# A change to a kernel

A Trainium2 kernel in raw Bass. Each change is traced through the code before it is run; then its result is given, and at the end why.

## The inputs

The reference program's inputs, by name, type and shape:

~~~text
x: float32 [128, 64, 384]
adj: float32 [128, 64, 64]
L0_gnn_Wl: float32 [2, 384, 384]
L0_gnn_bl: float32 [2, 384]
L0_gnn_Ws: float32 [2, 384, 384]
L0_gnn_bs: float32 [2, 384]
L0_gnn_Wr: float32 [2, 384, 384]
L0_gnn_br: float32 [2, 384]
L0_gnn_ln_w: float32 [2, 384]
L0_gnn_ln_b: float32 [2, 384]
L1_gnn_W_left: float32 [2, 384, 384]
L1_gnn_W_right: float32 [2, 384, 384]
L1_gnn_W_lin: float32 [2, 384, 384]
L1_gnn_b_lin: float32 [2, 384]
L1_gnn_ln_a: float32 [2, 384]
L1_gnn_ln_b: float32 [2, 384]
L2_gnn_Wq: float32 [384, 384]
L2_gnn_Wk: float32 [384, 384]
L2_gnn_Wv: float32 [384, 384]
L2_gnn_bv: float32 [384]
L2_gnn_Wo: float32 [384, 384]
L2_gnn_bo: float32 [384]
L3_gnn_Wq: float32 [384, 384]
L3_gnn_bq: float32 [384]
L3_gnn_Wk: float32 [384, 384]
L3_gnn_bk: float32 [384]
L3_gnn_Wv: float32 [384, 384]
L3_gnn_bv: float32 [384]
L3_gnn_beta: float32 []
~~~

## The kernel

This version passes the check below. Parts that the changes do not touch are left out, as marked.

~~~python
from contextlib import ExitStack
import concourse.bass as bass
from concourse import mybir
F32 = mybir.dt.float32
F32R = mybir.dt.float32r
ALU = mybir.AluOpType
ACT = mybir.ActivationFunctionType
AX = mybir.AxisListType
P = 128
S = 64
D = 384
KC = D // P
T = 4
R = T * P
GRAPHS = R // S
H = 12
HD = D // H
HP = P // HD
# ... lines 19 to 21 left out
RING = 4
# ... lines 23 to 35 left out
    def after(self, ins):
        self.eng.wait_ge(self.sem, self.mark(ins))
# ... lines 38 to 46 left out
def split_weights(sh, eng, part, first, end):
    for k in range(first, end):
        if part == "hi":
            eng.wait_ge(sh.w_in[k % 2], 16 * (k // 2 + 1))
            eng.tensor_copy(sh.whi[SLOT[k]][:, :, :], sh.stage[k % 2][:, :, :]).then_inc(sh.whi_done, 1)
        else:
            eng.wait_ge(sh.whi_done, k + 1)
            eng.tensor_tensor(sh.wlo[SLOT[k]][:, :, :], sh.stage[k % 2][:, :, :], sh.whi[SLOT[k]][:, :, :],
                              ALU.subtract).then_inc(sh.w_ready, 1)
# ... lines 56 to 60 left out
def rows_pass(nc, sh, groups, layer, first_weight, x_in, x_out, adj_d, adjt_d, vec_d):
# ... lines 62 to 71 left out
    def weights_of_slot(i, s):
        if not (isinstance(i, int) and i == 0):
            return 0, 0
        first = weight_from + at_start + 2 * s
        return min(first, weight_end), min(first + 2, weight_end)
    with ExitStack() as ctx:
        tag = f"l{layer}_"
        def sb(name, shape, dt=F32):
            return ctx.enter_context(nc.sbuf_tensor(tag + name, shape, dt))
        def sem(name):
            return ctx.enter_context(nc.semaphore(tag + name))
        vec = sb("vec", [P, 2, nvec, D])
        x = [sb(f"x{a}", [P, T, D]) for a in "ab"]
        z = [sb(f"z{a}", [P, T, D]) for a in "ab"]
        RW = R + S if soft else R
        hf = sb("hf", [P, KC, RW])
        hhi = sb("hhi", [P, KC, RW], F32R)
        hlo = sb("hlo", [P, KC, RW], F32R)
# ... lines 90 to 96 left out
            adjt = [sb(f"adjt{a}", [P, GRAPHS, S]) for a in "ab"]
            mask = [sb(f"mask{a}", [P, GRAPHS, S]) for a in "ab"]
            dmask = [sb(f"dmask{a}", [P, T, S]) for a in "ab"]
        else:
            val = sb("val", [P, T, DV])
            adjt = [sb(f"adjt{a}", [P, T, S]) for a in "ab"]
            mask = [sb(f"mask{a}", [P, 2, T, S]) for a in "ab"]
            adjn = [sb(f"adjn{a}", [P, T, S]) for a in "ab"]
# ... lines 105 to 111 left out
        ring = [ctx.enter_context(nc.psum_tensor(f"{tag}ring{k}", [P, 512], F32)) for k in range(RING)]
        scores = [ctx.enter_context(nc.psum_tensor(f"{tag}scores{k}", [P, 512], F32)) for k in range(2)]
# ... lines 114 to 118 left out
        x_loaded = [sem(f"x_loaded{a}") for a in "ab"]
        adj_loaded = [sem(f"adj_loaded{a}") for a in "ab"]
        stored = [sem(f"stored{a}") for a in "ab"]
        cleared = sem("cleared")
        t_done = sem("t_done")
# ... lines 124 to 127 left out
        lo_done = sem("lo_done")
# ... lines 129 to 134 left out
        v_evac = sem("v_evac")
# ... lines 136 to 150 left out
        x_used = sem("x_used")
# ... lines 152 to 157 left out
        def _(sync):
            def load_x(a, g, half):
                tiles = slice(T // 2 * half, T // 2 * (half + 1))
                sync.dma_start(x[a][:, tiles, :], x_in[g][:, tiles, :]).then_inc(x_loaded[a], 16)
            def load_adj(a, g):
                for b in range(2):
                    half = slice(S * b, S * b + S)
                    sync.dma_start(adjt[a][half, :, :], adjt_d[g] if soft else adjt_d[b][g]).then_inc(adj_loaded[a], 16)
                    if not soft:
                        sync.dma_start(adjn[a][half, :, :], adj_d[b][g]).then_inc(adj_loaded[a], 16)
# ... lines 168 to 310 left out
        def _(act):
# ... lines 312 to 332 left out
            def final_apply(g, a):
                act.wait_ge(fb_done, g + 1)
                for t in range(T):
                    ins = nc.scalar.activation(z[a][:, t, :], z[a][:, t, :], ACT.Identity, scale=FR[:, t:t + 1],
                                               bias=FB[:, t:t + 1])
                ins.then_inc(y_done, 1)
# ... lines 339 to 384 left out
        def _(dve):
# ... lines 386 to 388 left out
            def high_parts(n):
                for c in range(KC):
                    dve.wait_ge(f_done, KC * n + c + 1)
                    dve.wait_ge(lo_done, KC * n)
                    dve.wait_ge(v_done, NPROJ * n)
                    nc.vector.tensor_copy(hhi[:, c, :], hf[:, c, :]).then_inc(hi_done, 1)
            def values_out(n, l, ks, bank):
# ... lines 396 to 407 left out
            def maxima(n):
                dve.wait_ge(u_done, n + 1)
                dve.wait_ge(e_done, n)
                mx_step.begin(n)
                mx_step.after(nc.vector.tensor_reduce(NMX, scores[0][:, 0:T * S].rearrange("p (t j) -> p t j", t=T), AX.X,
                                                      ALU.max))
                nc.vector.tensor_scalar(NMX, NMX, -scale, None, ALU.mult).then_inc(mx_done, 1)
# ... lines 415 to 476 left out
            def final_stats(n, g, a):
                nc.vector.memset(small[:, 15, :], 0.0)
                for t in range(T):
                    ins = nc.vector.bn_aggr(faggr[:, t, :], fstats[:, t, :])
                fsteps.after(ins)
                nc.vector.tensor_scalar(FV, faggr[:, :, 1], 1e-5, None, ALU.add).then_inc(fv_ready, 1)
            def final_apply(n, g, a):
# ... lines 484 to 566 left out
        def _(pool):
            steps = Steps(pool, pool_steps, 4 * T + (4 if soft else 0))
            def low_parts(n):
                for c in range(KC):
                    pool.wait_ge(hi_done, KC * n + c + 1)
                    pool.wait_ge(v_done, NPROJ * n)
                    nc.gpsimd.tensor_tensor(hlo[:, c, :], hf[:, c, :], hhi[:, c, :], ALU.subtract).then_inc(lo_done, 1)
            def tri(k):
                return sh.tri[:, k:k + 1, :].broadcast_to([P, T, S])
            def final_power(g):
                pool.wait_ge(y_done, g)
                pool.wait_ge(fv_ready, g + 1)
                nc.gpsimd.tensor_tensor(FR, FV, sh.power[:, 0, :], ALU.pow).then_inc(fpow_done, 1)
# ... lines 580 to 638 left out
def first_pass(nc, sh, groups, xt_in, x_in, x_out, adjt_d, vec_d, row_d, col_d):
    iters = groups // 2
    passes = 4 * iters
    RW = R + S
# ... lines 643 to 652 left out
    with ExitStack() as ctx:
        tag = "l0_"
        def sb(name, shape, dt=F32):
            return ctx.enter_context(nc.sbuf_tensor(tag + name, shape, dt))
        def sem(name):
            return ctx.enter_context(nc.semaphore(tag + name))
        def bank(name):
            return ctx.enter_context(nc.psum_tensor(tag + name, [P, 512], F32))
# ... lines 661 to 665 left out
        zf = [sb(f"zf{a}", [P, T, D]) for a in "ab"]
        hf = sb("hf", [P, KC, RW])
        hhi = sb("hhi", [P, KC, RW], F32R)
        hlo = sb("hlo", [P, KC, RW], F32R)
# ... lines 670 to 675 left out
        adjt = [sb(f"adjt{a}", [P, GRAPHS, S]) for a in "ab"]
        mask = [sb(f"mask{a}", [P, GRAPHS, S]) for a in "ab"]
        dmask = [sb(f"dmask{a}", [P, T, S]) for a in "ab"]
# ... lines 679 to 683 left out
        ring = [bank(f"ring{k}") for k in range(RING)]
# ... lines 685 to 691 left out
        x_loaded = sem("x_loaded")
        adj_loaded = [sem(f"adj_loaded{a}") for a in "ab"]
        stored = [sem(f"stored{a}") for a in "ab"]
        cleared = sem("cleared")
        t_done = sem("t_done")
        f_done = sem("f_done")
        hi_done = sem("hi_done")
        lo_done = sem("lo_done")
# ... lines 700 to 704 left out
        v_evac = sem("v_evac")
# ... lines 706 to 719 left out
        x_used = sem("x_used")
# ... lines 721 to 726 left out
        def _(sync):
            def load_xt(g):
                sync.dma_start(hf[:, :, :], xt_in[g]).then_inc(xt_loaded, 16)
            def load_adj(g):
                for b in range(2):
                    half = slice(S * b, S * b + S)
                    sync.dma_start(adjt[g % 2][half, :, :], adjt_d[g]).then_inc(adj_loaded[g % 2], 16)
            def load_x(g):
                sync.dma_start(x[:, :, :], x_in[g]).then_inc(x_loaded, 16)
# ... lines 736 to 782 left out
        def _(pe):
            def scores(n):
# ... lines 785 to 796 left out
            def value(n, k):
# ... lines 798 to 801 left out
                for j, (hh, ww, c) in enumerate(terms):
                    if k == 0 and j < KC:
                        pe.wait_ge(hi_done, KC * n + c + 1)
                    if k == 0 and hh is hlo:
                        pe.wait_ge(lo_done, KC * n + c + 1)
# ... lines 807 to 809 left out
            def turn_rows(n, c, bank):
# ... lines 811 to 813 left out
                mm.then_inc(t_done, 1)
# ... lines 815 to 821 left out
            def context(n):
                pe.wait_ge(d_done, n + 1)
                pe.wait_ge(v_evac, NROW * (n + 1))
# ... lines 825 to 830 left out
            def slot(n):
                z_next = n + 1 < passes and not from_x(n + 1)
                for k in range(2 * T):
                    if n in (0, 2) and k % T == 0:
                        pe.wait_ge(sh.w_ready, 3 * (n // 2) + k // T + 1)
                    if k >= RING:
                        pe.wait_ge(v_evac, NROW * n + k - RING + 1)
                    elif k < 2 and not from_x(n):
                        pe.wait_ge(f_done, KC * turned(n) + k + 2)
                    else:
                        pe.wait_ge(v_evac, NROW * n - T + k + 1 if n else 0)
                    value(n, k)
                turn_e(n)
                if n in (0, 2):
                    pe.wait_ge(sh.w_ready, 3 * (n // 2) + 3)
# ... lines 846 to 852 left out
                if z_next:
                    for c in (1, 2):
                        pe.wait_ge(v_evac, NROW * n + T + c)
# ... lines 856 to 866 left out
        def _(act):
# ... lines 868 to 876 left out
            def apply(n):
                act.wait_ge(ab_done, n + 1)
                if from_x(n):
                    act.wait_ge(t_done, KC * (2 * (n // 4) + n % 4))
# ... lines 881 to 887 left out
            def diagonal_values(n):
                for t in range(T):
                    act.wait_ge(v_done, NPROJ * n + T + t + 1)
                    act.wait_ge(c_evac, T * n)
                    nc.scalar.activation(vdiag[:, t, 0:D], ring[t][:, 0:D], ACT.Copy).then_inc(vd_evac, 1)
            def rows(n):
                act.wait_ge(u_done, n)
                act.wait_ge(lo_done, KC * n)
                for c, b in enumerate((3, 0, 1)):
                    act.wait_ge(t_done, KC * turned(n) + c + 1)
# ... lines 898 to 901 left out
            def high_parts(n):
                if from_x(n):
                    act.wait_ge(xt_loaded, 16 * (group(n) + 1))
                else:
                    act.wait_ge(f_done, KC * (turned(n) + 1))
                act.wait_ge(v_done, NPROJ * n)
                for c in range(KC):
                    nc.scalar.activation(hhi[:, c, :], hf[:, c, :], ACT.Copy).then_inc(hi_done, 1)
            def final_apply(g):
                act.wait_ge(fb_done, g + 1)
                z = zf[g % 2]
                for t in range(T):
                    ins = nc.scalar.activation(z[:, t, :], z[:, t, :], ACT.Identity, scale=FR[:, t:t + 1],
                                               bias=FB[:, t:t + 1])
                ins.then_inc(y_done, 1)
# ... lines 917 to 934 left out
        def _(dve):
            steps = Steps(dve, dve_steps, 0)
            steps.begin(0)
            def context_out(n):
                dve.wait_ge(z0_done, T * n)
                for t in range(T):
                    dve.wait_ge(c_done, T * n + t + 1)
                    dve.wait_ge(vd_done, T * n + t + 1)
                    nc.vector.scalar_tensor_tensor(craw[:, t, :], vdiag[:, t, :], DIAG[:, t:t + 1],
                                                   cbank[t % 2][:, 0:DV], ALU.mult, ALU.add).then_inc(c_evac, 1)
            def maxima(n):
                dve.wait_ge(u_done, n + 1)
                dve.wait_ge(e_done, n)
                steps.after(nc.vector.tensor_reduce(NMX, uu[:, 0:T * S].rearrange("p (t j) -> p t j", t=T), AX.X, ALU.max))
                nc.vector.tensor_scalar(NMX, NMX, -scale, None, ALU.mult).then_inc(mx_done, 1)
            def variance(n):
# ... lines 951 to 961 left out
                nc.vector.tensor_scalar(VAR, VAR, 1e-12, None, ALU.add).then_inc(v_ready, 1)
            def scale_shift(n):
                dve.wait_ge(pow_done, n + 1)
                steps.after(nc.vector.tensor_tensor(AA, RSTD, REC, ALU.mult))
                nc.vector.scalar_tensor_tensor(BB, aggr[:, :, 0], -1.0, AA, ALU.mult, ALU.mult).then_inc(ab_done, 1)
            def values_out(n, ks):
                for k in ks:
# ... lines 969 to 975 left out
                    ins.then_inc(v_evac, 1)
# ... lines 977 to 981 left out
            def deltas(n):
# ... lines 983 to 985 left out
                nc.vector.tensor_tensor(dt_[:, :, :].rearrange("p g i -> p (g i)"), et[:, :],
                                        mask[n % 2][:, :, :].rearrange("p g i -> p (g i)"), ALU.mult).then_inc(d_done, 1)
            def final_sum(g, half):
                z = zf[g % 2]
                if half == 0:
                    dve.wait_ge(z_done, T * (g + 1))
                    dve.wait_ge(x_loaded, 16 * (g + 1))
# ... lines 993 to 998 left out
                if half:
                    ins.then_inc(x_used, 1)
            def final_variance(g):
                dve.wait_ge(x_used, g + 1)
# ... lines 1003 to 1006 left out
                nc.vector.tensor_scalar(FV, faggr[:, :, 1], 1e-5, None, ALU.add).then_inc(fv_ready, 1)
            def final_shift(g):
                dve.wait_ge(fpow_done, g + 1)
                nc.vector.scalar_tensor_tensor(FB, faggr[:, :, 0], -1.0, FR, ALU.mult, ALU.mult).then_inc(fb_done, 1)
# ... lines 1011 to 1049 left out
        def _(pool):
            steps = Steps(pool, pool_steps, 0)
            steps.begin(0)
            def low_parts(n):
                for c in range(KC):
                    pool.wait_ge(hi_done, KC * n + c + 1)
                    nc.gpsimd.tensor_tensor(hlo[:, c, :], hf[:, c, :], hhi[:, c, :], ALU.subtract).then_inc(lo_done, 1)
# ... lines 1057 to 1076 left out
            def gain_shift(n):
# ... lines 1078 to 1082 left out
                for t in range(T):
                    pool.wait_ge(pool_steps, gained[t])
                    nc.gpsimd.tensor_tensor(z[:, t, :], z[:, t, :], rowvec[:, 1, :], ALU.add).then_inc(z_done, 1)
# ... lines 1086 to 1090 left out
            def final_power(g):
                pool.wait_ge(fv_ready, g + 1)
                nc.gpsimd.tensor_tensor(FR, FV, sh.power[:, 0, :], ALU.pow).then_inc(fpow_done, 1)
# ... lines 1094 to 1118 left out
def heads_pass(nc, sh, groups, x_ins, x_outs, adj_d, rowvec_d, colvec_d, beta_d):
    slots = 2 * groups
    scales = (float(D) ** -0.5, float(HD) ** -0.5)
    UNITS = KC * T // 2
    HO = HD + 1
    def project(n):
        return 0 <= n < groups
    def weight(n, k):
        return SLOT[(12 if project(n) else 16) + k]
    def weights_of_slot(n):
        return min(15 + 2 * n, 19), min(17 + 2 * n, 19)
    with ExitStack() as ctx:
        def sb(name, shape, dt=F32):
            return ctx.enter_context(nc.sbuf_tensor("h_" + name, shape, dt))
        def sem(name):
            return ctx.enter_context(nc.semaphore("h_" + name))
        def bank(name):
            return ctx.enter_context(nc.psum_tensor("h_" + name, [P, 512], F32))
        rowvec = sb("rowvec", [P, 3, D])
        colvec = sb("colvec", [P, 2, KC])
        beta = sb("beta", [P, 1])
        x = [sb(f"x{a}", [P, T, D]) for a in "ab"]
        z = [sb(f"z{a}", [P, T, D]) for a in "ab"]
        hhi = sb("hhi", [P, KC, R], F32R)
        hlo = sb("hlo", [P, KC, R], F32R)
# ... lines 1144 to 1154 stand in the diff
        small = sb("small", [P, 3, T])
        stats = sb("stats", [P, T, 6])
        aggr = sb("aggr", [P, T, 2])
        o = sb("o", [P, T, D])
        ohi = sb("ohi", [P, T, KC, P], F32R)
        olo = sb("olo", [P, T, KC, P], F32R)
        ring = [bank(f"ring{k}") for k in range(2)]
        scores = [bank(f"scores{k}") for k in range(2)]
# ... lines 1163 to 1169 stand in the diff
        x_loaded = [sem(f"x_loaded{a}") for a in "ab"]
        adj_loaded = [sem(f"adj_loaded{a}") for a in "ab"]
        stored = [sem(f"stored{a}") for a in "ab"]
        cleared = sem("cleared")
        t_done = sem("t_done")
        hi_done = sem("hi_done")
        lo_done = sem("lo_done")
        qk_done = sem("qk_done")
        qk_evac = sem("qk_evac")
        v_done = sem("v_done")
        v_evac = sem("v_evac")
        s_done = sem("s_done")
        s_evac = sem("s_evac")
        mx_done = sem("mx_done")
        sub_done = sem("sub_done")
        exp_done = sem("exp_done")
        pt_done = sem("pt_done")
        pt_evac = sem("pt_evac")
        o_done = sem("o_done")
        n_done = sem("n_done")
        ot_done = sem("ot_done")
        ohi_done = sem("ohi_done")
        olo_done = sem("olo_done")
        w_done = sem("w_done")
        w_evac = sem("w_evac")
        x_used = sem("x_used")
# ... lines 1196 to 1198 left out
        y_done = sem("y_done")
        dve_steps = sem("dve_steps")
# ... lines 1201 to 1211 stand in the diff
                        .then_inc(adj_loaded[n % 2], 16)
# ... lines 1213 to 1250 stand in the diff
                    mm.then_inc(t_done, 1)
            def query_key(n, k):
# ... lines 1253 to 1262 stand in the diff
                    for j, (ww, hh) in enumerate(((sh.whi[w], hhi), (sh.whi[w], hlo), (sh.wlo[w], hhi))):
                        mm = nc.tensor.matmul(ring[k % 2][:, :], ww[:, c, m * P:(m + 1) * P], hh[:, c, :],
                                              start=(c == 0 and j == 0), stop=(c == KC - 1 and j == 2))
                mm.then_inc(qk_done, 1)
            def row_major(hi, lo, w, out):
                terms = [(hh(c), ww[:, c, :]) for hh, ww in ((hi, sh.whi[w]), (hi, sh.wlo[w]), (lo, sh.whi[w]))
                         for c in range(KC)]
                for j, (lhs, rhs) in enumerate(terms):
# ... lines 1271 to 1279 stand in the diff
                pe.wait_ge(s_evac, UNITS * n + 2 * c)
                for g in range(GRAPHS):
                    p0, t = S * (g % 2), g // 2
                    mm = nc.tensor.matmul(scores[t // 2][p0:p0 + S, t % 2 * HP * S:(t % 2 + 1) * HP * S],
                                          q[:, c, g * S:(g + 1) * S], keys[:, c, g, :, :].rearrange("p h j -> p (h j)"),
# ... lines 1285 to 1298 stand in the diff
                                                 prob[:, m // 2, t, m % 2 * 2:m % 2 * 2 + 2, :].rearrange("p h j -> p (h j)"),
                                                 sh.ident[:, :])
                    mm.then_inc(pt_done, 1)
# ... lines 1302 to 1311 stand in the diff
                        mm = nc.tensor.matmul(ot[t % 2][rows, 2 * m * HO:2 * (m + 1) * HO], probt[t % 2][:, m, rows],
                                              val[:, 2 * t + b, m, :, :].rearrange("p h f -> p (h f)"),
                                              start=True, stop=True)
                mm.then_inc(o_done, 1)
            def outputs_turned(n, ts):
                for t in ts:
                    pe.wait_ge(n_done, T * n + t + 1)
                    pe.wait_ge(pt_evac, 2 * T * (n + 1))
                    for c in range(KC):
                        mm = nc.tensor.transpose(output_banks[t][:, c * P:(c + 1) * P], o[:, t, c * P:(c + 1) * P],
                                                 sh.ident[:, :])
# ... lines 1323 to 1390 stand in the diff
                for c in range(KC):
                    act.wait_ge(t_done, KC * n + c + 1)
                    act.wait_ge(v_done, T * n)
                    nc.scalar.activation(hhi[:, c, :], row_banks[c][:, :], ACT.Copy).then_inc(hi_done, 1)
            def query_key(n, k):
# ... lines 1396 to 1398 left out
                if k % 2 == 0:
                    parts = [(slice(0, P), q[:, c, :], ring[0][:, :])]
                else:
                    parts = [(part, keys[part, c, :, h, :], ring[1][part, :].rearrange("p (g j) -> p g j", j=S))
                             for h in range(HP) for part in [slice(HD * h, HD * h + HD)]]
                for part, out, src in parts:
                    if project(n):
                        ins = nc.scalar.activation(out, src, ACT.Copy)
                    else:
                        ins = nc.scalar.activation(out, src, ACT.Identity, bias=colvec[part, k % 2, c:c + 1])
                ins.then_inc(qk_evac, 1)
# ... lines 1410 to 1416 stand in the diff
                    act.wait_ge(ot_done, T * n + t + 1)
                    act.wait_ge(w_done, T * n)
                    nc.scalar.activation(ohi[:, t, :, :].rearrange("p c j -> p (c j)"), output_banks[t][:, 0:D], ACT.Copy)\
                        .then_inc(ohi_done, 1)
            def probs_out(n, t):
                act.wait_ge(o_done, max(T * n + t - 1, 0))
                for half in range(2):
                    act.wait_ge(pt_done, 2 * (T * n + t) + half + 1)
                    nc.scalar.activation(probt[t % 2][:, PAIRS // 2 * half:PAIRS // 2 * (half + 1), :]
                                         .rearrange("p m i -> p (m i)"), pt[half][:, 0:PAIRS // 2 * P], ACT.Copy)\
                        .then_inc(pt_evac, 1)
            def final_apply(n):
                act.wait_ge(fb_done, n + 1)
                for t in range(T):
                    ins = nc.scalar.activation(z[n % 2][:, t, :], z[n % 2][:, t, :], ACT.Identity, scale=FR[:, t:t + 1],
                                               bias=FB[:, t:t + 1])
# ... lines 1433 to 1466 stand in the diff
            steps = Steps(dve, dve_steps, 0)
            steps.begin(0)
            def low_parts(n):
                for c in range(KC):
                    dve.wait_ge(hi_done, KC * n + c + 1)
                    nc.vector.tensor_tensor(hlo[:, c, :], row_banks[c][:, :], hhi[:, c, :], ALU.subtract).then_inc(lo_done, 1)
            def maxima(n, k):
# ... lines 1474 to 1480 stand in the diff
                        prob[:, c, 2 * u + t, :, :],
                        scores[u][:, t * HP * S:(t + 1) * HP * S].rearrange("p (h j) -> p h j", h=HP), scales[n // groups],
                        adjp[n % 2][:, 2 * u + t:2 * u + t + 1, :].broadcast_to([P, HP, S]), ALU.mult, ALU.add)
                ins.then_inc(s_evac, 1)
                dve.wait_ge(s_evac, UNITS * n + k + 1)
                if project(n):
                    nc.vector.tensor_reduce(amx[n % 2][:, c, ts, :].rearrange("p t h -> p (t h)"), row, AX.X, ALU.max,
                                            apply_absolute_value=True)
                nc.vector.tensor_reduce(mx[:, c, ts, :].rearrange("p t h -> p (t h)"), row, AX.X, ALU.max)\
# ... lines 1490 to 1496 stand in the diff
                for b in range(2):
                    rows = slice(S * b, S * b + S)
                    for p in range(2):
                        ins = nc.vector.tensor_tensor(val[S * p:S * p + S, 2 * t + b, :, p, 0:HD], src[rows, :, p, :],
                                                      bias[rows, :, p, :], ALU.add)
                ins.then_inc(v_evac, 1)
            def additive_mask(n):
# ... lines 1504 to 1512 stand in the diff
                if project(n):
                    dve.wait_ge(ot_done, max(T * (n - 1) + t + 1, 0))
# ... lines 1515 to 1518 left out
                steps.after(nc.vector.reciprocal(rec[:, t, :], out[:, :, HD]))
                if project(n):
                    recs = rec[:, t, :].rearrange("p (c h) -> p c h", c=KC)
                    steps.after(nc.vector.scalar_tensor_tensor(recs, amx[n % 2][:, :, t, :], 0.0, recs, ALU.is_gt, ALU.mult))
                nc.vector.tensor_tensor(dst.rearrange("p (h f) -> p h f", f=HD), out[:, :, 0:HD],
                                        rec[:, t, :].unsqueeze(2).broadcast_to([P, H, HD]), ALU.mult).then_inc(n_done, 1)
            def outputs_low(n, ts):
                for t in ts:
                    dve.wait_ge(ohi_done, T * n + t + 1)
# ... lines 1528 to 1542 stand in the diff
                for t in range(T):
                    ins = nc.vector.bn_aggr(aggr[:, t, :], stats[:, t, :])
                steps.after(ins)
                dve.wait_ge(y_done, n)
                nc.vector.tensor_scalar(FV, aggr[:, :, 1], 1e-5, None, ALU.add).then_inc(fv_ready, 1)
            def final_shift(n):
                dve.wait_ge(fpow_done, n + 1)
                nc.vector.scalar_tensor_tensor(FB, aggr[:, :, 0], -1.0, FR, ALU.mult, ALU.mult).then_inc(fb_done, 1)
# ... lines 1551 to 1557 left out
            low_parts(0)
# ... lines 1559 to 1606 stand in the diff
        @block.gpsimd
        def _(pool):
# ... lines 1609 to 1620 stand in the diff
                        ins = nc.gpsimd.tensor_tensor(z[n % 2][:, t, :], x[n % 2][:, t, :], rowvec[:, 1, :], ALU.add)
# ... lines 1622 to 1652 stand in the diff
    sh = Shared()
    def sb(name, shape, dt=F32):
        return ctx.enter_context(nc.sbuf_tensor(name, shape, dt))
    def sem(name):
        return ctx.enter_context(nc.semaphore(name))
    sh.whi = [sb(f"whi{k}", [P, KC, D], F32R) for k in range(LATE_SLOTS)]
# ... lines 1659 to 1667 stand in the diff
    sh.w_dram = [w.rearrange("(c p) n -> p c n", p=P) for w in weights]
    sh.w_in = [sem(f"w_in{k}") for k in range(2)]
    sh.whi_done = sem("whi_done")
    sh.w_ready = sem("w_ready")
    sh.const_in = sem("const_in")
    sh.const_count = 16 * 4
    with nc.Block() as block:
        @block.sync
        def _(sync):
            for dst, src in zip((sh.ident, sh.tri, sh.sides, sh.power), consts):
                sync.dma_start(dst[:], src).then_inc(sh.const_in, 16)
    return sh
def constants():
    import numpy as np
    j, i = np.arange(P)[:, None] % S, np.arange(S)[None, :]
    tri = np.stack([j > i, j == i, j < i, j >= i], 1).astype(np.float32)
    half = np.arange(P) // S
    sides = np.stack([np.where((half == b)[:, None], tri[:, 0], tri[:, 2]) for b in range(2)], 1)
# ... lines 1686 to 1688 left out
def build(nc, a):
    groups = a["x"].shape[0] // GRAPHS
    def rows(ap):
# ... lines 1692 to 1701 left out
    with ExitStack() as ctx:
        early = ctx.enter_context(ExitStack())
        sh = shared(nc, ctx, early, w, [a[f"const_{k}"] for k in ("eye", "tri", "sides", "power")])
# ... lines 1705 to 1743 left out
~~~

## The check

Each version is built for the chip and then run in the instruction-level simulator with its race detector on. The run must end, and the outputs must be finite and agree with the reference within bounds. A version can fail by a data race, a semaphore race, a deadlock, NaN or inf, wrong values, a read of memory that it has not written, or a refusal by the build. The simulator fills memory that was never written with NaN and refuses most reads of bytes that still belong to an earlier tile.

## Change 1, to the kernel above

~~~diff
--- before.py
+++ after.py
@@ -1144,11 +1144,10 @@
         q = sb("q", [P, KC, R])
         keys = sb("keys", [P, KC, GRAPHS, HP, S])
         val = sb("val", [P, GRAPHS, PAIRS, 2, HO])
-        prob = sb("prob", [P, KC, T, HP, S])
+        probs = [sb(f"prob{a}", [P, KC, T, HP, S]) for a in "ab"]
         probt = [sb(f"probt{k}", [P, PAIRS, P]) for k in range(2)]
         adjp = [sb(f"adjp{a}", [P, T, S]) for a in "ab"]
-        off = sb("off", [P, T, S])
-        on = sb("on", [P, T, S])
+        off = sh.stage[1][:, 0, 0:T * S].rearrange("p (t j) -> p t j", t=T)
         mx = sb("mx", [P, KC, T, HP])
         amx = [sb(f"amx{a}", [P, KC, T, HP]) for a in "ab"]
         rec = sb("rec", [P, T, H])
@@ -1163,7 +1162,7 @@
         pt = [bank(f"pt{k}") for k in range(2)]
         ot = [bank(f"ot{k}") for k in range(2)]
         FV, FR, FB = (small[:, k, :] for k in range(3))
-        row_banks = (scores[0], scores[1], ring[1])
+        row_banks = (pt[0], pt[1], ot[0])
         output_banks = (pt[0], pt[1], ot[0], ot[1])
         vec_in = sem("vec_in")
         col_in = sem("col_in")
@@ -1201,11 +1200,11 @@
         block = ctx.enter_context(nc.Block())
         @block.sync
         def _(sync):
-            def load_x(n):
-                g = n % groups
+            def load_x(n, half):
+                g, tiles = n % groups, slice(T // 2 * half, T // 2 * (half + 1))
                 if not project(n):
                     sync.wait_ge(stored[g % 2], 16 * (g // 2 + 1))
-                sync.dma_start(x[n % 2][:, :, :], x_ins[n // groups][g]).then_inc(x_loaded[n % 2], 16)
+                sync.dma_start(x[n % 2][:, tiles, :], x_ins[n // groups][g][:, tiles, :]).then_inc(x_loaded[n % 2], 16)
             def load_adj(n):
                 for b in range(2):
                     sync.dma_start(adjp[n % 2][S * b:S * b + S, :, :], adj_d[b][n % groups])\
@@ -1213,38 +1212,42 @@
             def store(n):
                 sync.wait_ge(y_done, n + 1)
                 sync.dma_start(x_outs[n // groups][n % groups], z[n % 2][:, :, :]).then_inc(stored[n % 2], 16)
-            load_x(0)
+            for half in range(2):
+                load_x(0, half)
             load_adj(0)
             for k in range(3):
                 sync.dma_start(rowvec[:, k, :], rowvec_d[k]).then_inc(vec_in, 16)
-            load_x(1)
+            for half in range(2):
+                load_x(1, half)
             load_adj(1)
             for k in range(2):
                 sync.dma_start(colvec[:, k, :], colvec_d[k], allow_slow_non_contiguous=True).then_inc(col_in, 16)
             sync.dma_start(beta[:, :], beta_d).then_inc(col_in, 16)
             load_weights(sh, sync, 15, 19)
             for n in range(slots):
-                if 0 < n and n + 1 < slots:
-                    sync.wait_ge(t_done, KC * n)
-                    sync.wait_ge(x_used, n)
-                    load_x(n + 1)
-                if 0 < n and n + 1 < slots:
-                    sync.wait_ge(s_evac, UNITS * n)
-                    load_adj(n + 1)
                 if n:
+                    if n + 1 < slots:
+                        sync.wait_ge(t_done, KC * n)
+                        for half in range(2):
+                            sync.wait_ge(x_used, 2 * (n - 1) + half + 1)
+                            load_x(n + 1, half)
+                        sync.wait_ge(s_evac, UNITS * n)
+                        load_adj(n + 1)
                     store(n - 1)
             store(slots - 1)
             for a in range(2):
                 sync.wait_ge(stored[a], 16 * groups)
         @block.tensor
         def _(pe):
-            def rows_turned(n):
-                pe.wait_ge(x_loaded[n % 2], 16 * (n // 2 + 1))
-                for c in range(KC):
-                    if c < 2:
-                        pe.wait_ge(s_evac, UNITS * n)
+            def rows_turned(n, cs):
+                pe.wait_ge(x_loaded[n % 2], 32 * (n // 2 + 1))
+                for c in cs:
+                    if project(n - 2):
+                        pe.wait_ge(olo_done, T * (n - 2) + c + 1)
+                    elif c < 2:
+                        pe.wait_ge(pt_evac, max(2 * T * (n - 1), 0))
                     else:
-                        pe.wait_ge(v_evac, T * n)
+                        pe.wait_ge(n_done, max(T * (n - 1) - 1, 0))
                     for t in range(T):
                         mm = nc.tensor.transpose(row_banks[c][:, t * P:(t + 1) * P], x[n % 2][:, t, c * P:(c + 1) * P],
                                                  sh.ident[:, :])
@@ -1253,10 +1256,10 @@
                 w, m = weight(n, k % 2), k // 2
                 if k >= 2:
                     pe.wait_ge(qk_evac, 2 * KC * n + k - 1)
-                elif k == 1:
-                    pe.wait_ge(lo_done, KC * (n + 1))
+                elif project(n - 2):
+                    pe.wait_ge(w_evac, T * (n - 2) + 3 + k)
                 else:
-                    pe.wait_ge(v_evac, max(T * n - 1, 0))
+                    pe.wait_ge(v_evac, max(T * (n - 1) + 3 + k, 0))
                 for c in range(KC):
                     if k == 0:
                         pe.wait_ge(lo_done, KC * n + c + 1)
@@ -1271,9 +1274,12 @@
                     mm = nc.tensor.matmul(out, lhs, rhs, start=(j == 0), stop=(j == len(terms) - 1))
                 return mm
             def value(n, t):
-                b = t % 2 if not project(n - 1) else (0, 0, 0, 1)[t]
+                if t < 2:
+                    pe.wait_ge(qk_evac, 2 * KC * n + 5 + t)
+                else:
+                    pe.wait_ge(v_evac, T * n + t - 1)
                 rows = slice(t * P, (t + 1) * P)
-                row_major(lambda c: hhi[:, c, rows], lambda c: hlo[:, c, rows], weight(n, 2), ring[b][:, 0:D])\
+                row_major(lambda c: hhi[:, c, rows], lambda c: hlo[:, c, rows], weight(n, 2), ring[t % 2][:, 0:D])\
                     .then_inc(v_done, 1)
             def chunk_scores(n, c):
                 pe.wait_ge(qk_evac, 2 * KC * n + 2 * c + 2)
@@ -1285,14 +1291,15 @@
                                           start=True, stop=True)
                 mm.then_inc(s_done, 1)
             def probs_turned(n, t):
+                prob = probs[n % 2]
                 pe.wait_ge(exp_done, UNITS * n + 2 * KC - 1 + t // 2)
                 for half in range(2):
                     if t:
                         pe.wait_ge(pt_evac, 2 * (T * n + t) - 1 + half)
-                    elif project(n - 1):
-                        pe.wait_ge(olo_done, T * (n - 1) + half + 1)
+                    elif n + 1 < slots:
+                        pe.wait_ge(lo_done, KC * (n + 1) + half + 1)
                     else:
-                        pe.wait_ge(pt_evac, max(2 * T * n - 1 + half, 0))
+                        pe.wait_ge(pt_evac, 2 * T * n)
                     for j in range(PAIRS // 2):
                         m = PAIRS // 2 * half + j
                         mm = nc.tensor.transpose(pt[half][:, j * P:(j + 1) * P],
@@ -1302,10 +1309,11 @@
             def output(n, t):
                 pe.wait_ge(pt_evac, 2 * (T * n + t + 1))
                 pe.wait_ge(v_evac, T * n + t + 1)
-                if t < 2 and project(n - 1):
-                    pe.wait_ge(olo_done, T * (n - 1) + t + 3)
-                else:
-                    pe.wait_ge(n_done, max(T * n + t - 1, 0))
+                pe.wait_ge(n_done, max(T * n + t - 1, 0))
+                if t == 0 and n + 1 < slots:
+                    pe.wait_ge(lo_done, KC * (n + 2))
+                if t == 1 and project(n - 1):
+                    pe.wait_ge(olo_done, T * n)
                 for m in range(PAIRS):
                     for b in range(2):
                         rows = slice(S * b, S * b + S)
@@ -1323,68 +1331,59 @@
                     mm.then_inc(ot_done, 1)
             def result(n, t):
                 pe.wait_ge(olo_done, T * n + t + 1)
-                row_major(lambda c: ohi[:, t, c, :], lambda c: olo[:, t, c, :], weight(n, 3), ring[0 if t == 0 else 1][:, 0:D])\
+                if t < 2:
+                    pe.wait_ge(v_evac, T * (n + 1) + 3 + t)
+                else:
+                    pe.wait_ge(w_evac, T * n + t - 1)
+                row_major(lambda c: ohi[:, t, c, :], lambda c: olo[:, t, c, :], weight(n, 3), ring[t % 2][:, 0:D])\
                     .then_inc(w_done, 1)
             pe.wait_ge(sh.w_ready, 15)
-            rows_turned(0)
+            rows_turned(0, range(KC))
+            for k in range(2 * KC):
+                query_key(0, k)
+            chunk_scores(0, 0)
+            chunk_scores(0, 1)
             for n in range(slots):
-                before = project(n - 1)
-                if n == groups:
-                    pe.wait_ge(sh.w_ready, 19)
-                query_key(n, 0)
-                if n:
-                    output(n - 1, 3)
-                query_key(n, 1)
+                before, more = project(n - 1), n + 1 < slots
+                value(n, 0)
                 if before:
                     outputs_turned(n - 1, range(0, 2))
-                query_key(n, 2)
-                chunk_scores(n, 0)
-                query_key(n, 3)
+                value(n, 1)
                 if before:
                     outputs_turned(n - 1, range(2, 4))
-                query_key(n, 4)
-                chunk_scores(n, 1)
-                query_key(n, 5)
-                pe.wait_ge(qk_evac, 2 * KC * n + 5)
+                value(n, 2)
+                value(n, 3)
+                if more:
+                    rows_turned(n + 1, range(KC))
+                chunk_scores(n, 2)
                 if before:
                     if n == 1:
                         pe.wait_ge(sh.w_ready, 16)
-                    result(n - 1, 0)
-                    chunk_scores(n, 2)
-                    result(n - 1, 1)
-                    pe.wait_ge(w_evac, T * (n - 1) + 1)
-                    value(n, 0)
-                    pe.wait_ge(w_evac, T * (n - 1) + 2)
-                    result(n - 1, 2)
-                    pe.wait_ge(v_evac, T * n + 1)
-                    value(n, 1)
-                    pe.wait_ge(w_evac, T * (n - 1) + 3)
-                    result(n - 1, 3)
-                    probs_turned(n, 0)
-                    pe.wait_ge(v_evac, T * n + 2)
-                    value(n, 2)
-                    probs_turned(n, 1)
-                    output(n, 0)
-                    pe.wait_ge(w_evac, T * n)
-                    value(n, 3)
-                else:
-                    value(n, 0)
-                    chunk_scores(n, 2)
-                    value(n, 1)
-                    probs_turned(n, 0)
-                    pe.wait_ge(v_evac, T * n + 1)
-                    value(n, 2)
-                    probs_turned(n, 1)
-                    output(n, 0)
-                    pe.wait_ge(v_evac, T * n + 2)
-                    value(n, 3)
+                    for t in range(T):
+                        result(n - 1, t)
+                if n + 1 == groups:
+                    pe.wait_ge(sh.w_ready, 19)
+                if more:
+                    query_key(n + 1, 0)
+                    query_key(n + 1, 1)
+                probs_turned(n, 0)
+                if more:
+                    query_key(n + 1, 2)
+                    chunk_scores(n + 1, 0)
+                probs_turned(n, 1)
+                output(n, 0)
+                if more:
+                    query_key(n + 1, 3)
                 probs_turned(n, 2)
                 output(n, 1)
-                if n + 1 < slots:
-                    rows_turned(n + 1)
+                if more:
+                    query_key(n + 1, 4)
                 probs_turned(n, 3)
                 output(n, 2)
-            output(slots - 1, 3)
+                if more:
+                    chunk_scores(n + 1, 1)
+                    query_key(n + 1, 5)
+                output(n, 3)
         @block.scalar
         def _(act):
             def high_parts(n):
@@ -1410,7 +1409,7 @@
             def exponential(n, k):
                 c, u = k // 2, k % 2
                 act.wait_ge(sub_done, UNITS * n + k + 1)
-                e = prob[:, c, 2 * u:2 * u + 2, :, :].rearrange("p t h j -> p (t h j)")
+                e = probs[n % 2][:, c, 2 * u:2 * u + 2, :, :].rearrange("p t h j -> p (t h j)")
                 nc.scalar.activation(e, e, ACT.Exp).then_inc(exp_done, 1)
             def outputs_high(n, ts):
                 for t in ts:
@@ -1433,34 +1432,43 @@
                 ins.then_inc(y_done, 1)
             act.wait_ge(cleared, 2)
             high_parts(0)
+            for k in range(2 * KC):
+                query_key(0, k)
+            for k in range(2 * (KC - 1)):
+                exponential(0, k)
             for n in range(slots):
-                before = project(n - 1)
-                if n == groups:
+                before, more = project(n - 1), n + 1 < slots
+                if n + 1 == groups:
                     act.wait_ge(col_in, 16 * 3)
-                query_key(n, 0)
-                query_key(n, 1)
-                query_key(n, 2)
+                if n and not before:
+                    final_apply(n - 1)
                 if before:
-                    outputs_high(n - 1, range(0, 2))
-                exponential(n, 0)
-                query_key(n, 3)
-                if before:
-                    outputs_high(n - 1, range(2, 4))
-                exponential(n, 1)
-                query_key(n, 4)
-                exponential(n, 2)
-                query_key(n, 5)
-                exponential(n, 3)
+                    outputs_high(n - 1, range(T))
+                if more:
+                    high_parts(n + 1)
                 exponential(n, 4)
                 exponential(n, 5)
+                if more:
+                    query_key(n + 1, 0)
+                    query_key(n + 1, 1)
                 probs_out(n, 0)
+                if more:
+                    query_key(n + 1, 2)
+                if before:
+                    final_apply(n - 1)
                 probs_out(n, 1)
-                if n:
-                    final_apply(n - 1)
+                if more:
+                    query_key(n + 1, 3)
                 probs_out(n, 2)
-                if n + 1 < slots:
-                    high_parts(n + 1)
+                if more:
+                    exponential(n + 1, 0)
+                    exponential(n + 1, 1)
+                    query_key(n + 1, 4)
                 probs_out(n, 3)
+                if more:
+                    query_key(n + 1, 5)
+                    exponential(n + 1, 2)
+                    exponential(n + 1, 3)
             final_apply(slots - 1)
         @block.vector
         def _(dve):
@@ -1474,7 +1482,9 @@
                 c, u = k // 2, k % 2
                 ts = slice(2 * u, 2 * u + 2)
                 dve.wait_ge(s_done, KC * n + c + 1)
-                dve.wait_ge(pt_done, 2 * T * n)
+                dve.wait_ge(pt_done, max(2 * T * (n - 1), 0))
+                dve.wait_ge(sub_done, max(UNITS * (n - 1) + k + 1, 0))
+                prob = probs[n % 2]
                 row = prob[:, c, ts, :, :].rearrange("p t h j -> p (t h) j")
                 for t in range(2):
                     ins = nc.vector.scalar_tensor_tensor(
@@ -1490,7 +1500,7 @@
                     .then_inc(mx_done, 1)
             def values_out(n, t):
                 bias = rowvec[:, 2 * (n // groups), :].rearrange("p (m q f) -> p m q f", q=2, f=HD)
-                bank = ring[t % 2 if not project(n - 1) else (0, 0, 0, 1)[t]]
+                bank = ring[t % 2]
                 dve.wait_ge(v_done, T * n + t + 1)
                 dve.wait_ge(o_done, max(T * (n - 1) + t + 1, 0))
                 src = bank[:, 0:D].rearrange("p (m q f) -> p m q f", q=2, f=HD)
@@ -1504,9 +1514,10 @@
                 dve.wait_ge(adj_loaded[n % 2], 32 * (n // 2 + 1))
                 if not project(n):
                     m = adjp[n % 2][:, :, :]
-                    nc.vector.tensor_scalar(off[:, :, :], m, 0.0, 1.0, ALU.is_gt, ALU.subtract)
-                    steps.after(nc.vector.tensor_scalar(on[:, :, :], m, beta[:, 0:1], None, ALU.mult))
-                    steps.after(nc.vector.scalar_tensor_tensor(m, off[:, :, :], 9e15, on[:, :, :], ALU.mult, ALU.add))
+                    ins = nc.vector.tensor_scalar(off, m, 0.0, 1.0, ALU.is_gt, ALU.subtract)
+                    steps.after(ins)
+                    steps.after(nc.vector.tensor_scalar(m, m, beta[:, 0:1], None, ALU.mult))
+                    steps.after(nc.vector.scalar_tensor_tensor(m, off, 9e15, m, ALU.mult, ALU.add))
             def divide(n, t):
                 out = ot[t % 2][:, 0:H * HO].rearrange("p (h f) -> p h f", f=HO)
                 dve.wait_ge(o_done, T * n + t + 1)
@@ -1528,15 +1539,15 @@
                     nc.vector.tensor_tensor(olo[:, t, :, :].rearrange("p c j -> p (c j)"), output_banks[t][:, 0:D],
                                             ohi[:, t, :, :].rearrange("p c j -> p (c j)"), ALU.subtract).then_inc(olo_done, 1)
             def result_out(n, t):
-                dve.wait_ge(x_used, n + 1)
+                dve.wait_ge(x_used, 2 * n + 2)
                 dve.wait_ge(w_done, T * n + t + 1)
-                nc.vector.tensor_tensor(z[n % 2][:, t, :], ring[0 if t == 0 else 1][:, 0:D], z[n % 2][:, t, :], ALU.add)\
+                nc.vector.tensor_tensor(z[n % 2][:, t, :], ring[t % 2][:, 0:D], z[n % 2][:, t, :], ALU.add)\
                     .then_inc(w_evac, 1)
             def final_stats(n):
                 if project(n):
                     dve.wait_ge(w_evac, T * (n + 1))
                 else:
-                    dve.wait_ge(x_used, n + 1)
+                    dve.wait_ge(x_used, 2 * n + 2)
                 for t in range(T):
                     ins = nc.vector.bn_stats(stats[:, t, :], z[n % 2][:, t, :])
                 steps.after(ins)
@@ -1559,48 +1570,48 @@
             dve.wait_ge(vec_in, 16 * 3)
             dve.wait_ge(col_in, 16 * 3)
             additive_mask(0)
+            for k in range(2 * (KC - 1)):
+                maxima(0, k)
             for n in range(slots):
-                before = project(n - 1)
+                before, more = project(n - 1), n + 1 < slots
                 if n:
                     divide(n - 1, 3)
-                maxima(n, 0)
-                maxima(n, 1)
+                values_out(n, 0)
                 if before:
-                    outputs_low(n - 1, range(0, 4))
-                split_weights(sh, dve, "hi", *weights_of_slot(n))
-                maxima(n, 2)
-                maxima(n, 3)
-                if n + 1 < slots:
-                    additive_mask(n + 1)
-                if n and not before:
-                    final_stats(n - 1)
+                    outputs_low(n - 1, range(0, 2))
+                values_out(n, 1)
+                if before:
+                    outputs_low(n - 1, range(2, 4))
+                values_out(n, 2)
+                values_out(n, 3)
+                if more:
+                    low_parts(n + 1)
                 maxima(n, 4)
                 if before:
                     result_out(n - 1, 0)
                 maxima(n, 5)
                 if before:
-                    result_out(n - 1, 1)
-                    values_out(n, 0)
-                    result_out(n - 1, 2)
-                    values_out(n, 1)
-                    result_out(n - 1, 3)
+                    for t in range(1, T):
+                        result_out(n - 1, t)
+                split_weights(sh, dve, "hi", *weights_of_slot(n))
+                if n:
                     final_stats(n - 1)
-                    values_out(n, 2)
+                if more:
+                    if n + 1 == groups:
+                        dve.wait_ge(sh.w_ready, 19)
+                    additive_mask(n + 1)
+                if n:
                     final_shift(n - 1)
-                    divide(n, 0)
-                    values_out(n, 3)
-                else:
-                    if n:
-                        final_shift(n - 1)
-                    values_out(n, 0)
-                    values_out(n, 1)
-                    values_out(n, 2)
-                    divide(n, 0)
-                    values_out(n, 3)
+                if more:
+                    maxima(n + 1, 0)
+                divide(n, 0)
+                if more:
+                    maxima(n + 1, 1)
                 divide(n, 1)
-                if n + 1 < slots:
-                    low_parts(n + 1)
                 divide(n, 2)
+                if more:
+                    maxima(n + 1, 2)
+                    maxima(n + 1, 3)
             divide(slots - 1, 3)
             final_stats(slots - 1)
             final_shift(slots - 1)
@@ -1609,12 +1620,12 @@
             def take_off(n, k):
                 c, u = k // 2, k % 2
                 ts = slice(2 * u, 2 * u + 2)
-                row = prob[:, c, ts, :, :].rearrange("p t h j -> p (t h) j")
+                row = probs[n % 2][:, c, ts, :, :].rearrange("p t h j -> p (t h) j")
                 pool.wait_ge(mx_done, UNITS * n + k + 1)
                 nc.gpsimd.tensor_tensor(row, row, mx[:, c, ts, :].rearrange("p t h -> p (t h)").unsqueeze(2)
                                         .broadcast_to([P, 2 * HP, S]), ALU.subtract).then_inc(sub_done, 1)
             def residual(n, ts):
-                pool.wait_ge(x_loaded[n % 2], 16 * (n // 2 + 1))
+                pool.wait_ge(x_loaded[n % 2], 32 * (n // 2 + 1))
                 for t in ts:
                     if project(n):
                         pool.wait_ge(stored[n % 2], 16 * (n // 2))
@@ -1622,31 +1633,33 @@
                     else:
                         pool.wait_ge(n_done, T * n + t + 1)
                         ins = nc.gpsimd.tensor_tensor(z[n % 2][:, t, :], z[n % 2][:, t, :], x[n % 2][:, t, :], ALU.add)
-                    if t == T - 1:
+                    if t % 2:
                         ins.then_inc(x_used, 1)
             def final_power(n):
                 pool.wait_ge(fv_ready, n + 1)
                 nc.gpsimd.tensor_tensor(FR, FV, sh.power[:, 0, :], ALU.pow).then_inc(fpow_done, 1)
             pool.wait_ge(vec_in, 16 * 3)
+            for k in range(2 * (KC - 1)):
+                take_off(0, k)
             for n in range(slots):
-                before = project(n - 1)
+                before, more = project(n - 1), n + 1 < slots
                 if n and not before:
                     residual(n - 1, range(T - 1, T))
-                take_off(n, 0)
-                take_off(n, 1)
-                split_weights(sh, pool, "lo", *weights_of_slot(n))
-                take_off(n, 2)
-                take_off(n, 3)
-                if n and not before:
-                    final_power(n - 1)
                 if project(n):
                     residual(n, range(T))
                 take_off(n, 4)
                 take_off(n, 5)
-                if before:
+                split_weights(sh, pool, "lo", *weights_of_slot(n))
+                if n:
                     final_power(n - 1)
+                if more:
+                    take_off(n + 1, 0)
+                    take_off(n + 1, 1)
                 if not project(n):
                     residual(n, range(T - 1))
+                if more:
+                    take_off(n + 1, 2)
+                    take_off(n + 1, 3)
             residual(slots - 1, range(T - 1, T))
             final_power(slots - 1)
 def shared(nc, ctx, early, weights, consts):
@@ -1659,9 +1672,9 @@
     sh.wlo = [sb(f"wlo{k}", [P, KC, D], F32R) for k in range(LATE_SLOTS)]
     sh.stage = [sb(f"stage{k}", [P, KC, D]) for k in range(2)]
     sh.ident = sb("ident", [P, P])
-    sh.tri = sb("tri", [P, 4, S])
-    sh.sides = sb("sides", [P, 2, S])
     sh.power = sb("power", [P, 2, T])
+    sh.tri = early.enter_context(nc.sbuf_tensor("tri", [P, 4, S], F32))
+    sh.sides = early.enter_context(nc.sbuf_tensor("sides", [P, 2, S], F32))
     for k in range(LATE_SLOTS, SLOTS):
         sh.whi.append(early.enter_context(nc.sbuf_tensor(f"whi{k}", [P, KC, D], F32R)))
         sh.wlo.append(early.enter_context(nc.sbuf_tensor(f"wlo{k}", [P, KC, D], F32R)))
~~~

### Trace

1. The hunks, in order.
- Buffers: `prob` becomes `probs[2]`. `off` becomes a view of `sh.stage[1]`, and `on` goes.
- `row_banks` moves from scores/ring[1] to `(pt[0], pt[1], ot[0])`.
- Sync: x loads go by halves, so `x_loaded` counts 32 per slot and `x_used` counts 2 per slot.
- PE: `rows_turned`, `query_key`, `value`, `probs_turned`, `output` and `result` get new waits, and the loop is pipelined one slot ahead.
- ACT, DVE and Pool: orders follow that pipeline. `maxima` gets two waits.
- `shared`: `tri` and `sides` move to the `early` stack.

2. Space. `prob` is 3·4·4·64 fp32 (HD 32, HP 4) = 12288 B. One more copy adds 12288. `off` and `on` (1024 each) leave, and `tri` (1024) and `sides` (512) leave the late part. Net growth is 8704 B in heads_pass. The total cannot be formed, since LATE_SLOTS, DV and the remaining buffers are left out.

3. Do `tri` and `sides` have a reader in heads_pass? No printed heads line uses them. `const_in` still counts four DMAs. Does the early part grow? `tri` and `sides` existed there before, so only their place changes.

4. `off` over `stage[1]`. `stage[1]` receives the odd-numbered weights 15 and 17 through `load_weights(…15, 19)`. `weights_of_slot`: n=0 gives 15,16; n=1 gives 17,18; n=2 gives none. Projecting slots do not touch `off`. The first use is `additive_mask(groups)`, called in slot groups−1 after `wait_ge(sh.w_ready, 19)`. The last split is done by then, on DVE and Pool alike. With groups ≥ 2, DVE in slot 1 issues the "hi" split before that wait. For groups=2, slot 1 runs `split_weights hi(17,19)` and then waits 19, which Pool satisfies from the same slot. The `off` shape [P, T·S] = 256 ≤ 384 fits in one row. The mask order off, then m·beta in place, then the combination, has `steps.after` at each stage. That closes it.

5. PE prologue. `rows_turned(0)`: `project(-2)` is false; c<2 waits max(-8,0)=0; c=2 waits 0. `query_key(0,0)` waits `v_evac ≥ max(-4+3,0)=0`; k=1 waits max(0,0)=0. k≥2 waits `qk_evac ≥ k−1`. ACT supplies these in its own prologue, and `chunk_scores(0,0)` waits 2 and (0,1) waits 4.

6. Scores banks. `chunk_scores(n,c)` waits `s_evac ≥ 6n+2c`, so (n+1,0) needs 6n+6, all maxima of slot n. DVE runs maxima(n,5) before the results. PE before that has `result(n-1,*)`, whose own waits are checked in step 9.

7. Ring in the steady slot. `value(n,0)` waits `qk_evac ≥ 6n+5`, ring[0] free after k=4; t=1 waits 6n+6, ring[1] free after k=5. Values 2 and 3 wait `v_evac` 4n+1 and 4n+2. ring[0] then holds value 2, ring[1] value 3. `result(n-1,0)` waits `v_evac ≥ 4n+3`, result 1 waits 4n+4, and results 2 and 3 wait `w_evac` 4(n−1)+1 and +2. `query_key(n+1,0)` with `project(n-1)` waits w_evac 4(n−1)+3 and k=1 waits +4. Without results it waits `v_evac` 4n+3 and 4n+4. Every ring reuse is closed.

8. pt/ot banks. In slot n with `before`, `outputs_turned(n-1)` writes banks pt0, pt1, ot0, ot1 after `pt_evac ≥ 8n` and `n_done`. For t=0 it needs n_done 4(n−1)+1. Does ot[0] get overwritten by outputs_turned(n-1, 2) only after divide(n-1,2)? It waits n_done 4(n−1)+3, which is that divide. t=3 waits 4n, the divide from ot[1]. Then `rows_turned(n+1)` has project(n−1) and waits `olo_done` 4(n−1)+c+1, covering pt0, pt1, ot0 in turn. Without results, c<2 waits `pt_evac` 8n and c=2 waits n_done 4n−1, the third divide of slot n−1, ot[0]. `probs_turned(n,0)` waits `lo_done` 3(n+1)+half+1, which frees pt0 and pt1; `output(n,0)` waits 3(n+2), which frees ot0. `output(n,1)` waits `olo_done ≥ 4n`, freeing ot1; the non-before path has n_done 4n for ot1. For the last slot, `probs_turned` waits only `pt_evac ≥ 8n`. With groups ≥ 2, slot slots−2 is not projecting, so no outputs were turned there. If groups were 1, slots−1=1 would have before true; GRAPHS-sized groups and the two-parity loads make that unlikely.

9. Cross-engine progress in slot n with before. PE: value 0 → DVE: divide(n−1,3), values_out 0 (needs `o_done ≥ 4(n−1)+1`), outputs_low 0,1. ACT: outputs_high(n−1, all) with `w_done ≥ 4(n−1)`, that is results of slot n−2, issued in PE slot n−1. `high_parts(n+1)` needs `t_done` 3(n+1)+c+1 and `v_done ≥ 4(n+1)`, the four values of slot n. PE issues rows_turned(n+1) after value(n,3). DVE `low_parts(n+1)` follows, then maxima(n,4) on chunk 2. Result(n−1,t) comes next and DVE takes 0 before maxima(n,5); result 2 waits w_evac +1 and result 3 waits +2, both from DVE. Progress holds.

10. Does `hhi` get overwritten early? ACT waits for the values of slot n; the query and key matmuls precede them in PE order. `hlo` is written by DVE after `hi_done`, so it is covered transitively. `q` and `keys`: `query_key(n+1,0)` on ACT writes q[:,0] after `qk_done`, whose matmul follows chunk_scores(n,2) on PE. MATMULs complete in order by the Trainium skill's TensorE page, so q's readers are finished. `keys` likewise.

11. `prob` and `mx`. `maxima(n)` waits `pt_done ≥ 8(n−1)`, which frees probs[n%2] last read in slot n−2. `mx` is single: maxima(n,k) overwrites what take_off(n−1,k) read, and `sub_done ≥ 6(n−1)+k+1` is exactly that. `amx` alternates, and maxima(n+1,0) writes amx[(n+1)%2] while divide(n,*) reads amx[n%2]; divide(n−1,3) precedes on DVE. Is same-engine WAR enough for the divide before? Later DVE waits depend on its `n_done`.

12. `probt` and exponentials. `exponential(n+1,0)` on ACT sits after probs_out(n,2). `probs_turned(n,t)` waits `exp_done` 6n+5 or 6n+6. Could exponentials of n+1 satisfy that early? ACT order puts n+1's later, so no.
Is there a cycle? ACT before probs_out(n,3) needs sub_done of maxima(n+1,1). DVE has maxima(n+1,1) after divide(n,0), which needs output(n,0). PE output(n,0) needs pt_evac from probs_out(n,0), earlier on ACT. `query_key(n+1,4)` on ACT needs PE k=4, after output(n,1), needing probs_out(n,1) only. PE probs_turned(n,3) precedes output(n,2). Then DVE divide(n,2) precedes maxima(n+1,2), whose chunk_scores(n+1,1) follows output(n,2). ACT query_key 5 comes after probs_out(n,3), while PE's query_key 5 waits `qk_evac` 6(n+1)+4, k=3, done. No cycle.

13. Final path. ACT with before: final_apply(n−1) sits before probs_out(n,1). It needs fb_done, from DVE final_shift(n−1), needing Pool final_power(n−1). Pool reaches it after take_off(n,5) and its split; DVE reaches it before maxima(n+1,0). Without before, ACT runs final_apply(n−1) **first in slot n**, ahead of `high_parts(n+1)`. It waits `fb_done ≥ n`, so final_shift(n−1), which DVE issues in slot n only after `low_parts(n+1)` and maxima(n,5).

14. Can that wait be met? `low_parts(n+1)` on DVE waits `hi_done ≥ 3(n+1)+1`. Only `high_parts(n+1)` on ACT raises it, and ACT is held in final_apply(n−1) before it. The condition `if n and not before` is true for n = groups+1 through slots−1, and `more` holds while n+1<slots. For n=groups+1 with groups ≥ 3 the cycle closes: ACT waits for DVE's fb_done, DVE waits for ACT's hi_done. For groups=2, n=3=slots−1 has no `more`; there DVE still needs maxima(3,5) before final_shift(2). maxima(3,4) needs only chunk_scores(3,2) and `sub_done ≥ 17`, not exponentials. Pool take_off(3,4) and (3,5) need mx_done only, so that case would progress.

15. Recheck of placement: the diff's ACT lines run `if n and not before: final_apply(n - 1)`, then `if before: outputs_high`, then `if more: high_parts(n + 1)`. DVE has `low_parts(n + 1)` before `final_shift(n - 1)` on every path. No other printed line raises `fb_done`. The hang needs groups ≥ 3; first_pass works on `groups // 2` and double parity buffers suggest a larger even number, 4 or more.

16. Forecast. The memory hazards traced close. The ranking fault is the ACT/DVE cycle in the first non-`before` slot with a successor, certain on every schedule if groups ≥ 3. A deadlock is expected.

Verdict before the run: it deadlocks (chance of passing: 8 in 100).

### Result

The version deadlocked.

~~~text
DeadlockException: Deadlock detected!
simulate(): machine quiescent with 52 timeline(s) still parked — deadlock:
  core 0 I-22648: parked on SemWait { wait: SyncWait { sync_type: semaphore, id: 216, ant_name: Some("h_y_done"), wait_mode: sem_ge_imm, wait_value: Some(17), wait_reg: None }, receive_overhead_ns: 0 }
  core 0 I-28205: parked on SemWait { wait: SyncWait { sync_type: semaphore, id: 193, ant_name: Some("h_lo_done"), wait_mode: sem_ge_imm, wait_value: Some(55), wait_reg: None }, receive_overhead_ns: 29 }
~~~

## Trying a fix

Step 14 found this cycle. `h_lo_done` 55 is KC * 18 + 1, waited for by `query_key(18, 0)` in slot 17; `h_y_done` 17 is `store(16)`. ACT sits in `final_apply(16)` before `high_parts(18)`, while DVE's `low_parts(18)` precedes `final_shift(16)`.

~~~diff
--- before.py
+++ after.py
@@ -1441,6 +1441,4 @@
                 if n + 1 == groups:
                     act.wait_ge(col_in, 16 * 3)
-                if n and not before:
-                    final_apply(n - 1)
                 if before:
                     outputs_high(n - 1, range(T))
@@ -1455,5 +1453,5 @@
                 if more:
                     query_key(n + 1, 2)
-                if before:
+                if n:
                     final_apply(n - 1)
                 probs_out(n, 1)
~~~

`high_parts(n + 1)` and the exponentials no longer wait for `final_shift(n - 1)`, which DVE issues before `divide(n, 0)` on both paths. At its new place `final_apply(n - 1)` needs nothing that later ACT work supplies, and each slot still raises `y_done` once. `FV` stays guarded by `y_done`. No space or semaphore is added. The risk is a hazard in the later non-projecting slots that the hang hid, or one resting on left-out lines of `divide`. Chance of passing: 85 in 100.

The patched version passed the check.

The run confirms that the two edits together clear the hang and that nothing hidden failed; it was not made on a chip. The patch cures the fault. It gives up only the early `final_apply(n - 1)` in slots without `before`, so `store(n - 1)` there comes behind `probs_out(n, 0)`. The forecast's "and the exponentials no longer wait" is false for slot n + 1: `exponential(n + 1, 0)` to `exponential(n + 1, 3)` still follow `final_apply(n - 1)`.

## Why change 1 failed

The rule that decides is the order of calls on each engine together with its waits: by the Trainium skill ACT and DVE queues are strict FIFO, and its page on debugging hangs lists unsatisfiable waits as a cause, so a chip would hang too (not run). The kernel before the change also ran `final_apply(n - 1)` before `high_parts(n + 1)`, but its DVE ran `final_shift(n - 1)` before `low_parts(n + 1)`.

The trace in hindsight. The forecast was right. Step 14 decided it, from the placement found in step 13, and step 15 confirmed it.

Four side statements are false:
- Step 6, "DVE runs maxima(n,5) before the results": with `before`, DVE runs `result_out(n - 1, 0)` between `maxima(n, 4)` and `maxima(n, 5)`, as step 9 says; only results 1 to 3 come after.
- Step 8, "For the last slot, `probs_turned` waits only `pt_evac ≥ 8n`": at t = 0 it first waits `exp_done` ≥ 6n+5 as well.
- Step 12, "needing probs_out(n,1) only": `output(n, 1)` also waits `v_evac` ≥ 4n+2, `n_done` ≥ 4n and, with `project(n - 1)`, `olo_done` ≥ 4n.
- Step 14, "needs only chunk_scores(3,2) and `sub_done ≥ 17`": `maxima(3, 4)` also waits `pt_done` ≥ 2·4·2 = 16.

None of them touches the cycle. Steps 8 and 15 guessed at the group count. The message implies 16, so the condition groups ≥ 3 holds. Step 2 left the space total open; the simulated run shows that the build accepted it. The trace named no second fault, and the patched version's run showed none.

To carry over. When a software pipeline is shifted by a slot, compare for each branch the order of paired calls on both engines: here a wait for `fb_done` must not precede the `high_parts` that DVE's `low_parts` needs before it can reach `final_shift`.
